# A change to a kernel

A Trainium2 kernel in Tile for eight cores. Each change is traced through the code before it is run; then its result is given, and at the end why.

## The inputs

The reference program's inputs, by name, type and shape, before any split over the cores:

~~~text
x: bfloat16 [1, 256, 512]
ctx_1024: bfloat16 [1, 25088, 512]
L0_xattn_Wq: bfloat16 [128, 512]
L0_xattn_bq: bfloat16 [128]
L0_xattn_Wk: bfloat16 [128, 512]
L0_xattn_bk: bfloat16 [128]
L0_xattn_Wv: bfloat16 [512, 512]
L0_xattn_bv: bfloat16 [512]
L0_attn_w_q: bfloat16 [1024, 512]
L0_attn_w_kv: bfloat16 [128, 512]
L0_attn_w_out: bfloat16 [512, 1024]
L0_attn_ln_g: bfloat16 [512]
L0_attn_ln_b: bfloat16 [512]
L0_attn_lno_g: bfloat16 [512]
L0_attn_lno_b: bfloat16 [512]
L0_ffn_gate_w: bfloat16 [512, 64]
L0_ffn_shared_gate_w: bfloat16 [512, 1]
L0_ffn_shared_gate_up_w: bfloat16 [512, 2048]
L0_ffn_shared_down_w: bfloat16 [1024, 512]
L0_ffn_expert_gate_up_w: bfloat16 [64, 512, 512]
L0_ffn_expert_down_w: bfloat16 [64, 256, 512]
~~~

## The kernel

This version passes the check below. Parts that the changes do not touch are left out, as marked.

~~~python
import math
import concourse.bass as bass
from concourse import mybir
from concourse.masks import make_identity
BF = mybir.dt.bfloat16
F32 = mybir.dt.float32
I32 = mybir.dt.int32
ACTF = mybir.ActivationFunctionType
ALU = mybir.AluOpType
ET = mybir.EngineType
AX = mybir.AxisListType
GROUPS = [list(range(8))]
CORES = ("core_a", "core_b", "hbm")
SL = 3136
EPS = 1e-5
CHUNKS = [(0, 256), (256, 256)] + [(512 + 512 * i, 512) for i in range(4)] + [(3072, 64), (2560, 512)]
KP_AT = {0: 2, 2: 3, 4: 4, 6: 5, 8: 6, 9: 7}
ROUNDS = 2
def input_shard_spec():
    return {
        "ctx_1024": (None, CORES, None),
        "L0_ffn_shared_down_w": (CORES, None),
    }
def kernel(tc, ins, outs):
    nc = tc.nc
    V, S, PE, G, SY = nc.vector, nc.scalar, nc.tensor, nc.gpsimd, nc.sync
# ... lines 27 to 30 left out
    def exchange(recv_tile, send_tile, how, pattern, stream, sizes=None):
        with tc.collective(replica_groups=GROUPS, shared_outs=[recv_tile], sems=1, stream=stream) as cc:
            (recv,) = cc.sems
            inc = cc.remote_dma_broadcast_einops(recv_tile, send_tile, remote_sem=recv, sizes=sizes, **{how: pattern})
            cc.wait_inc(recv, inc, acquire=[recv_tile])
# ... lines 36 to 39 left out
    ):
        wrm = W.tile([128, 512], BF, name="wrm")
        V.memset(wrm[:], 0.0)
        xn_ = [W.tile([128, 512], BF, name=f"xn{a}") for a in range(2)]
        for a in range(2):
            SY.dma_start(out=xn_[a][:], in_=x[a * 128 : a * 128 + 128, :])
        wk2 = W.tile([128, 2, 512], BF, name="wk2")
        S.dma_start(out=wk2[:, 1, :], in_=ins["L0_xattn_Wq"][:, :])
        S.dma_start(out=wk2[:, 0, :], in_=ins["L0_xattn_Wk"][:, :])
        dummy = W.tile([128, 2], F32, name="dummy")
        S.activation(dummy[:, 0:1], wrm[:, 0:1], ACTF.Sigmoid)
        cT = W.tile([128, 4, SL], BF, name="cT")
        cN = W.tile([128, 25, 512], BF, name="cN")
        def load_t(ci):
            s0, n = CHUNKS[ci]
            SY.dma_start_transpose(out=cT[:, :, s0 : s0 + n], in_=ctx[s0 : s0 + n, :])
        def load_n(ci):
            s0, n = CHUNKS[ci]
            t0, m = s0 // 128, n // 128
            if m:
                SY.dma_start(out=cN[:, t0 : t0 + m, :], in_=ctx[s0 : s0 + m * 128, :].rearrange("(a p) f -> p a f", p=128))
            else:
                SY.dma_start(out=cN[:n, t0, :], in_=ctx[s0 : s0 + n, :])
        load_n(0)
        rows = W.tile([2, 128], BF, name="rows")
# ... lines 65 to 72 left out
        wv2 = W.tile([128, 4, 512], BF, name="wv2")
        SY.dma_start(out=wv2[:], in_=ins["L0_xattn_Wv"].rearrange("(a p) f -> p a f", p=128))
        wkv2 = W.tile([128, 512], BF, name="wkv2")
        SY.dma_start(out=wkv2[:], in_=ins["L0_attn_w_kv"][:, :])
        wvT = W.tile([128, 5, 512], BF, name="wvT")
        bvb = W.tile([128, 512], BF, name="bvb")
        SY.dma_start(out=bvb[:], in_=ins["L0_xattn_bv"][:].partition_broadcast(128))
        wq2 = W.tile([128, 8, 512], BF, name="wq2")
# ... lines 81 to 84 left out
        xct = W.tile([128, 128], BF, name="xct")
        for c in range(4):
            SY.dma_start(out=xct[c * 32 : c * 32 + 32, :], in_=x[bass.ds(pid_sy * 32, 32), c * 128 : c * 128 + 128])
        gw = W.tile([128, 4, 65], BF, name="gw")
        SY.dma_start(out=gw[:, :, 0:64], in_=ins["L0_ffn_gate_w"].rearrange("(k p) e -> p k e", p=128))
        ident = W.tile([128, 128], BF, name="ident")
        make_identity(nc, ident[:])
        nhalf = W.tile([128, 2], F32, name="nhalf")
        G.memset(nhalf[:], -0.5)
        ip = W.tile([128, 1], I32, name="ip")
        G.iota(ip[:], pattern=[[0, 1]], base=0, channel_multiplier=1)
        r8 = W.tile([128, 8], F32, name="r8")
        G.iota(r8[:], pattern=[[1, 8]], base=0, channel_multiplier=0, allow_small_or_imprecise_dtypes=True)
        r256 = W.tile([128, 256], F32, name="r256")
        G.iota(r256[:], pattern=[[1, 256]], base=0, channel_multiplier=0, allow_small_or_imprecise_dtypes=True)
        sel0 = W.tile([16, 4, 4, 32], F32, name="sel0")
        G.iota(sel0[:], pattern=[[4, 4], [1, 4], [0, 32]], base=0, channel_multiplier=-1, allow_small_or_imprecise_dtypes=True)
        zacc = T.tile([128, 2, 256], F32, name="zacc")
        G.memset(zacc[:], 0.0)
        with tc.psum_pool(name="ps1", bufs=1, reuse_waits="tile") as PS:
            def warm(n):
                pw_ = PS.tile([128, 512], F32, name="pw_", tag="warm")
                for _ in range(n):
                    PE.matmul(pw_[:], lhsT=wrm[:, :128], rhs=wrm[:], start=True, stop=True)
            st = T.tile([128, 2, 6], F32, name="st")
            mv = T.tile([128, 2, 2], F32, name="mv")
            rs = [T.tile([128, 1], F32, name=f"rs{a}") for a in range(2)]
            xT = [T.tile([128, 4, 128], BF, name=f"xT{a}") for a in range(2)]
            qpT = T.tile([128, 256], BF, name="qpT")
            vecs = W.tile([128, 8], F32, name="vecs")
            bk, bq = vecs[:, 0:1], vecs[:, 1:2]
            wkqT = [W.tile([128, 4, 128], BF, name=f"wkqT{i}") for i in range(2)]
            wkT, wqT = wkqT
            kps = {}
            def kp_mm(ci):
                s0, n = CHUNKS[ci]
                kp = PS.tile([128, 512], F32, name="kp", tag="kp", bufs=2)
                for k in range(4):
                    PE.matmul(kp[:, :n], lhsT=wkT[:, k, :], rhs=cT[:, k, s0 : s0 + n], start=k == 0, stop=k == 3)
                return kp
            def kp_evac(ci, kp):
                n = CHUNKS[ci][1]
                kpT = T.tile([128, 512], BF, name="kpT", bufs=4)
                if ci < 2:
                    S.activation(kpT[:, :n], kp[:, :n], ACTF.Identity, bias=bk)
                else:
                    for h in range(0, n, 256):
                        e = min(h + 256, n)
                        V.tensor_scalar(out=kpT[:, h:e], in0=kp[:, h:e], scalar1=bk, scalar2=None, op0=ALU.add)
                kps[ci] = kpT
            def do_kp(ci):
                kp_evac(ci, kp_mm(ci))
            def turn(src, copy, dst, tag="z", bufs=3):
                pt = PS.tile([128, 4, 128], BF, name="pt", tag=tag, bufs=bufs)
                for k in range(4):
                    PE.transpose(pt[:, k, :], src[:, k * 128 : k * 128 + 128], ident[:])
                copy(dst, pt[:])
            def row_scale(a):
                V.bn_stats(out=st[:, a, :], in_=xn_[a][:])
                V.bn_aggr(out=mv[:, a, :], in_=st[:, a, :])
                V.tensor_scalar(out=rs[a][:], in0=mv[:, a, 1:2], scalar1=EPS, scalar2=None, op0=ALU.add)
                G.tensor_tensor(out=rs[a][:], in0=rs[a][:], in1=nhalf[:, 0:1], op=ALU.pow)
            warm(5)
            wqm = T.tile([128, 1], F32, name="wqm")
            wqj = T.tile([128, 512], BF, name="wqj")
            S.activation(wqj[:], wk2[:, 1, :], ACTF.Copy, scale=1.0 / 512, accum_out=wqm[:])
            row_scale(0)
            for a in range(2):
                turn(xn_[a], S.copy, xT[a][:], f"acc{a}", 1)
            wqc = T.tile([128, 512], BF, name="wqc")
            V.tensor_scalar(out=wqc[:], in0=wk2[:, 1, :], scalar1=wqm[:], scalar2=None, op0=ALU.subtract)
            row_scale(1)
            turn(wk2[:, 0, :], S.copy, wkT[:], "kp", 2)
            turn(wqc, V.tensor_copy, wqT[:])
            prow = PS.tile([128, 16], BF, name="prow", tag="kp", bufs=2)
            PE.transpose(prow[:, :2], rows[:, :], ident[:2, :2])
            S.copy(vecs[:, 0:2], prow[:, :2])
            turn(cN[:, 0, :], S.copy, cT[:, :, 0:128])
            turn(cN[:, 1, :], V.tensor_copy, cT[:, :, 128:256])
            qt = [T.tile([128, 128], BF, name=f"qt{a}") for a in range(2)]
            pq = [PS.tile([128, 128], F32, name="pq", tag=f"acc{a}") for a in range(2)]
# ... lines 166 to 171 left out
            pqt = PS.tile([128, 2, 128], BF, name="pqt", tag="z", bufs=3)
# ... lines 173 to 176 left out
            acc = [PS.tile([128, 512], F32, name="acc0", tag="acc0")]
            acc += [PS.tile([128, 256], F32, name=f"acc1{c}", tag=("acc1", "warm")[c]) for c in range(2)]
            sc = 1.0 / math.sqrt(128.0)
            units = []
            for ci, (s0, n) in enumerate(CHUNKS):
                for h in range(0, n, 256):
                    units.append((ci, h, [128, 128] if n - h >= 256 else [n - h]))
            def do_z(u):
                ci, h, tiles = units[u]
                p, nt = tiles[0], len(tiles)
                pz = PS.tile([128, 2, 256], F32, name="pz", tag="z", bufs=3)
                for t in range(nt):
                    PE.matmul(pz[:p, t, :], lhsT=kps[ci][:, h + t * 128 : h + t * 128 + p], rhs=qpT[:], start=True, stop=True)
                z = T.tile([128, 2, 256], BF, name="z", bufs=4)
                for t in range(nt) if u == 0 else [slice(0, nt)]:
                    S.activation(z[:p, t, :], pz[:p, t, :], ACTF.Sigmoid, scale=sc)
                return z
            ipf = W.tile([128, 2], F32, name="ipf")
            sel = W.tile([16, 4, 128], BF, name="sel")
            gct = W.tile([128, 4, 128], F32, name="gct")
            blk = W.tile([128, 4, 32], F32, name="blk")
            mask = W.tile([128, 2, 256], BF, name="mask")
            tri = W.tile([64, 64], BF, name="tri")
            jrow = W.tile([64, 8], F32, name="jrow")
            icol = W.tile([64, 1], BF, name="icol")
            ones = W.tile([128, 16], BF, name="ones")
            pidf = W.tile([128, 1], F32, name="pidf")
            pid_g = G.partition_id()
            G.tensor_copy(out=pidf[:], in_=r8[:, bass.ds(pid_g, 1)])
            def consts_a():
                ipm = W.tile([128, 1], I32, name="ipm")
# ... lines 208 to 219 left out
            def consts_b():
                thr = W.tile([128, 1], F32, name="thr")
                V.scalar_tensor_tensor(out=thr[:], in0=pidf[:], scalar=32.0, in1=ipf[:, 0:1], op0=ALU.mult, op1=ALU.add)
                for i in range(2):
                    V.tensor_scalar(out=mask[:, i, :], in0=r256[:], scalar1=thr[:], scalar2=-1e30, op0=ALU.is_gt, op1=ALU.mult)
            def consts_c():
                V.tensor_scalar(out=tri[:], in0=r256[:64, :64], scalar1=ipf[:64, 1:2], scalar2=None, op0=ALU.is_gt)
                V.tensor_scalar(out=jrow[:], in0=r8[:64, :], scalar1=8.0, scalar2=pidf[:64], op0=ALU.mult, op1=ALU.add)
                V.tensor_copy(out=icol[:], in_=ipf[:64, 1:2])
                V.tensor_scalar(out=sel[:], in0=sel0[:].rearrange("p i c t -> p i (c t)"), scalar1=0.0, scalar2=None, op0=ALU.is_equal)
            identf = W.tile([128, 128], F32, name="identf")
            own = W.tile([128, 2, 32], BF, name="own")
            epsc = W.tile([128, 2], F32, name="epsc")
            ones32 = W.tile([128, 32], BF, name="ones32")
            avg = W.tile([128, 128], BF, name="avg")
            def consts_f():
                V.memset(epsc[:, 0:1], 0.0)
                V.memset(epsc[:, 1:2], 128.0 * EPS)
                V.memset(ones32[:], 1.0)
                V.memset(avg[:], 1.0 / 512)
                V.tensor_scalar(out=identf[:], in0=r256[:, :128], scalar1=ipf[:, 1:2], scalar2=None, op0=ALU.is_equal)
                ipn = W.tile([128, 1], I32, name="ipn")
                V.tensor_single_scalar(ipn[:], ip[:], 15, op=ALU.bitwise_and)
                ipg = W.tile([128, 1], F32, name="ipg")
                V.tensor_copy(out=ipg[:], in_=ipn[:])
                for b in range(2):
                    V.tensor_scalar(out=own[:, b, :], in0=r256[:, :32], scalar1=-16.0 * b, scalar2=ipg[:], op0=ALU.add, op1=ALU.is_equal)
            gT = W.tile([128, 4], F32, name="gT")
            bT = W.tile([128, 4], BF, name="bT")
            sgc = W.tile([128, 4], BF, name="sgc")
            def consts_d():
                pr2 = PS.tile([128, 20], BF, name="pr2", tag="kp", bufs=2)
                PE.transpose(pr2[:], rows2[:], ident[:20, :20])
                S.activation(gT[:], pr2[:, 0:4], ACTF.Copy, scale=1.0 / math.sqrt(1.0 + EPS))
                S.copy(bT[:], pr2[:, 4:8])
                S.copy(sgc[:], pr2[:, 16:20])
            def consts_e():
                pgb = PS.tile([128, 4, 128], F32, name="pgb", tag="kp", bufs=2)
                for i in range(2, 4):
                    PE.matmul(pgb[:, i, :], lhsT=sel[:, i, :], rhs=rows2[:16, :], start=True, stop=True)
                S.copy(gct[:, 2:4, :], pgb[:, 2:4, :])
            rows2 = W.tile([20, 128], BF, name="rows2")
            def load_rows2():
                for i, nm in enumerate(("ln_g", "ln_b", "lno_g", "lno_b")):
                    G.dma_start(out=rows2[4 * i : 4 * i + 4, :], in_=ins["L0_attn_" + nm][:].rearrange("(o p) -> o p", o=4))
                G.dma_start(out=rows2[16:20, :], in_=ins["L0_ffn_shared_gate_w"].rearrange("(o p) u -> o (p u)", o=4))
            consts = {3: load_rows2, 4: consts_a, 5: consts_b, 6: consts_c, 7: consts_d, 8: consts_e}
            def accumulate(u, z, b, c, t):
                ci, h, tiles = units[u]
                ti = (CHUNKS[ci][0] + h) // 128 + t
                p = tiles[0]
                dst = acc[0][:, c * 256 : c * 256 + 256] if b == 0 else acc[1 + c][:]
                f0 = (2 * b + c) * 128
                PE.matmul(
                    dst, lhsT=cN[:p, ti, f0 : f0 + 128], rhs=z[:p, t, :], start=ti == 0 and (b == 1 or c == 0), stop=ti == 23, skip_group_check=True
                )
            zs = {0: do_z(0)}
            held = []
            for u, (ci, h, tiles) in enumerate(units):
# ... lines 279 to 289 left out
                if u + 2 < len(units):
                    for t in range(nt):
                        for c in range(2):
                            accumulate(u, zs[u], 1, c, t)
                else:
                    held += [(u, t) for t in range(nt)]
                V.tensor_tensor(out=zacc[:p, :nt, :], in0=zacc[:p, :nt, :], in1=zs[u][:p, :nt, :], op=ALU.add)
# ... lines 297 to 303 left out
            a1a = T.tile([128, 8, 3, 32], BF, name="a1a")
            a1b_ = T.tile([128, 4096], BF, name="a1b_", tag="awo")
            a1b = a1b_[:, :512].rearrange("p (s k t) -> p s k t", s=8, k=2)
            S.copy(a1a[:, :, 0:2, :], acc[0][:].rearrange("p (k s t) -> p s k t", k=2, s=8))
            V.tensor_tensor(
                out=a1a[:, :, 2, :],
# ... lines 310 to 313 left out
            V.tensor_copy(out=a1b[:, :, 0, :], in_=acc[1][:].rearrange("p (s t) -> p s t", s=8))
            S.copy(a1b[:, :, 1, :], acc[2][:].rearrange("p (s t) -> p s t", s=8))
        b1a = T.tile([128, 8, 3, 32], BF, name="b1a")
        exchange(b1a[:], a1a[:], "rearrange", "R p S k t -> S p R k t", "e1a")
        b1b = T.tile([128, 8, 2, 32], BF, name="b1b")
        exchange(b1b[:], a1b, "rearrange", "R p S k t -> S p R k t", "e1b")
        wo2 = T.tile([128, 4, 1024], BF, name="wo2", tag="awo")
# ... lines 321 to 323 left out
        kvb = T.tile([128, 1024 + 512], BF, name="kvb", tag="kvb")
        kvm = kvb[:, :64].rearrange("p (t n) -> p t n", t=2)
        blkm = blk[:].rearrange("p c t -> p (c t)")
        def square_sum(src, sums, share):
            sq = T.tile([128, 128], F32, name="sq", bufs=2)
            V.tensor_tensor_reduce(out=sq[:], in0=src, in1=src, scale=1.0, scalar=128.0 * share, op0=ALU.mult, op1=ALU.add, accum_out=sums[:, 1:2])
        def rsqrt(ps, floor, meanwhile):
            nv = T.tile([128, 1], F32, name="nv_", bufs=2)
            V.tensor_scalar(out=nv[:], in0=ps[:, 0:1], scalar1=ps[:, 0:1], scalar2=ps[:, 1:2], op0=ALU.mult, op1=ALU.subtract)
            r = T.tile([128, 1], F32, name="r_", bufs=3)
            v = T.tile([128, 1], F32, name="v_", bufs=2)
            V.tensor_scalar(out=v[:], in0=nv[:], scalar1=-1.0, scalar2=floor, op0=ALU.mult, op1=ALU.max)
            G.tensor_tensor(out=r[:], in0=v[:], in1=nhalf[:, 0:1], op=ALU.pow)
            meanwhile()
            return r[:]
        with tc.psum_pool(name="ps2", bufs=1, reuse_waits="tile") as PS:
            psims = [PS.tile([128, 2, 256], F32, name="psim", tag="sim", bufs=2) for _ in range(2)]
            pwm = PS.tile([128, 512], F32, name="pwm")
            def fill(*cols):
                for n in cols:
                    PE.matmul(pwm[:, :n], lhsT=wrm[:, :128], rhs=wrm[:, :n], start=True, stop=True)
            def put_mask(par):
                PE.matmul(psims[par][:].rearrange("p h n -> p (h n)"), lhsT=ident[:], rhs=mask[:].rearrange("p h n -> p (h n)"), start=True, stop=False, skip_group_check=True)
            def wv_t(j, copy):
                tp = PS.tile([128, 2, 512], BF, name="tp", tag="tr", bufs=3)
                for i in range(2):
                    for a in range(4):
                        PE.transpose(tp[:, i, a * 128 : a * 128 + 128], wv2[:, a, (2 * j + i) * 128 : (2 * j + i) * 128 + 128], ident[:])
                copy(wvT[:, 2 * j : 2 * j + 2, :], tp[:])
            wq2T = W.tile([128, 4, 1024], BF, name="wq2T")
            def wq_mm(a0, tp, ks):
                for k in ks:
                    for a in range(2):
                        PE.transpose(tp[:, k, a * 128 : a * 128 + 128], wq2[:, a0 + a, k * 128 : k * 128 + 128], ident[:])
            def wq_t(a0, copy):
                tp = PS.tile([128, 4, 256], BF, name="tp", tag="tr", bufs=3)
                wq_mm(a0, tp, range(4))
                copy(wq2T[:, :, a0 * 128 : a0 * 128 + 256], tp[:])
            wo2T = W.tile([128, 8, 512], BF, name="wo2T")
            def wo_mm(hp):
                tp = PS.tile([128, 2, 512], BF, name="tp", tag="tr", bufs=3)
                for j in range(2):
                    for c in range(4):
                        PE.transpose(tp[:, j, c * 128 : c * 128 + 128], wo2[:, c, (hp + j) * 128 : (hp + j) * 128 + 128], ident[:])
                return tp
            def wo_t(hp, copy):
                copy(wo2T[:, hp : hp + 2, :], wo_mm(hp)[:])
            wv_t(0, V.tensor_copy)
            wv_t(1, S.copy)
            wkvd = W.tile([128, 4, 2, 2, 64], BF, name="wkvd")
            tk = PS.tile([128, 4, 128], BF, name="tk", tag="tr", bufs=3)
# ... lines 375 to 378 left out
            xcT = T.tile([128, 4, 32], BF, name="xcT")
            pxt = PS.tile([128, 128], BF, name="pxt", tag="small", bufs=2)
            PE.transpose(pxt[:], xct[:], ident[:])
            V.tensor_copy(out=xcT[:].rearrange("p k t -> p (k t)"), in_=pxt[:])
            wq_t(0, S.copy)
            pgs = PS.tile([128, 64], F32, name="pgs", tag="small", bufs=2)
            for c in range(4):
                PE.matmul(pgs[c * 32 : c * 32 + 32, :], lhsT=ones32[:], rhs=gw[:, c, 0:64], start=True, stop=True, tile_position=(0, c * 32), skip_group_check=True)
            gsum = T.tile([128, 64], BF, name="gsum")
            G.tensor_copy(out=gw[:, :, 64], in_=sgc[:])
            V.tensor_scalar(out=gsum[:], in0=pgs[:], scalar1=-512.0, scalar2=None, op0=ALU.mult)
            tT = T.tile([128, 5, 32], BF, name="tT")
            pra = PS.tile([128, 96], F32, name="pra", tag="small", bufs=2)
            for r in range(8):
                PE.matmul(pra[:], lhsT=ident[:], rhs=b1a[:, r].rearrange("p k t -> p (k t)"), start=r == 0, stop=r == 7)
            prb = PS.tile([128, 64], F32, name="prb", tag="small", bufs=2)
# ... lines 395 to 397 left out
            def wv_rows(k, c):
                return bvb[:, c * 128 : c * 128 + 128] if k == 2 else wvT[:, k - (k > 2), c * 128 : c * 128 + 128]
            pvT = PS.tile([128, 4, 32], F32, name="pvT", tag="small", bufs=2)
            def project(ks):
                for k in ks:
                    for c in range(4):
                        PE.matmul(pvT[:, c, :], lhsT=wv_rows(k, c), rhs=tT[:, k, :], start=k == 0 and c == 0, stop=k == 4, skip_group_check=True)
            tq = PS.tile([128, 4, 256], BF, name="tp", tag="tr", bufs=3)
            wq_mm(2, tq, (0, 1))
            project((0, 1, 2))
            wq_mm(2, tq, (2, 3))
            S.copy(wq2T[:, :, 256:512], tq[:])
            V.tensor_copy(out=tT[:, 3:5].rearrange("p k t -> p (k t)"), in_=prb[:])
            project((3, 4))
            x1f = T.tile([128, 4, 32], BF, name="x1f")
            V.tensor_tensor(out=x1f[:], in0=pvT[:], in1=xcT[:], op=ALU.add)
            wq_t(4, S.copy)
            pmean = PS.tile([128, 32], F32, name="pmean", tag="tr", bufs=3)
            pst = PS.tile([32, 2], F32, name="pst", tag="small", bufs=2)
            sqf = T.tile([128, 4, 32], BF, name="sqf")
# ... lines 418 to 423 left out
            xc1 = T.tile([128, 4, 32], F32, name="xc1")
            V.tensor_tensor(out=xc1[:], in0=x1f[:], in1=pmean[:].unsqueeze(1).to_broadcast([128, 4, 32]), op=ALU.subtract)
            two = EPS * EPS / (1.0 + EPS)
            nv = T.tile([32, 1], F32, name="nv")
            V.tensor_scalar(out=nv[:], in0=pst[:, 0:1], scalar1=pst[:, 0:1], scalar2=pst[:, 1:2], op0=ALU.mult, op1=ALU.subtract)
            vv = T.tile([32, 1], F32, name="vv")
            V.tensor_scalar(out=vv[:], in0=nv[:], scalar1=-1.0, scalar2=two, op0=ALU.mult, op1=ALU.max)
            r1 = T.tile([32, 1], F32, name="r1")
            G.tensor_tensor(out=r1[:], in0=vv[:], in1=nhalf[:32, 0:1], op=ALU.pow)
            wq_t(6, S.copy)
            put_mask(0)
            xq = T.tile([128, 4, 33], BF, name="xq")
            V.tensor_tensor(out=xq[:, :, 0:32], in0=xc1[:], in1=gT[:].unsqueeze(2).to_broadcast([128, 4, 32]), op=ALU.mult)
            V.tensor_copy(out=xq[:, :, 32], in_=bT[:])
            pkv = PS.tile([128, 2, 33], F32, name="pkv", tag="small", bufs=2)
# ... lines 439 to 441 left out
            kvf = T.tile([128, 2, 33], F32, name="kvf")
            V.tensor_copy(out=kvf[:], in_=pkv[:])
            cv = kvf[:, 1, 32:33]
            pq2 = PS.tile([128, 8, 33], F32, name="pq2", tag="tr", bufs=3)
            def queries(hps):
                for hp in hps:
                    for k in range(4):
                        PE.matmul(pq2[:, hp, :], lhsT=wq2T[:, k, hp * 128 : hp * 128 + 128], rhs=xq[:, k, :], start=k == 0, stop=k == 3)
            queries(range(3))
            rt = PS.tile([128, 32], F32, name="rt", tag="small", bufs=2)
# ... lines 452 to 454 left out
            kva = T.tile([128, 8, 2, 32], BF, name="kva")
            exchange(kva[:], kvm, "repeat", "R p t n -> S p R t n", "e2")
            sgd = T.tile([128, 1024 + 512], BF, name="sgd", tag="kvb")
            sgu = sgd[:, :1024].rearrange("p (k g i) -> p k g i", k=4, g=2)
            sdn = sgd[:, 1024:]
            SY.dma_start(out=sdn, in_=ins["L0_ffn_shared_down_w"][:, :])
            sg_src = ins["L0_ffn_shared_gate_up_w"].rearrange("(k p) (g i) -> p k g i", p=128, g=2)
            for gi in range(2):
                SY.dma_start(out=sgu[:, :, gi, :], in_=sg_src[:, :, gi, bass.ds(pid_sy * 128, 128)])
            rts = T.tile([128, 32], F32, name="rts")
            V.tensor_scalar(out=rts[:], in0=rt[:], scalar1=1.0 / 64, scalar2=None, op0=ALU.mult)
            q2f = T.tile([128, 8, 32], F32, name="q2f")
            V.tensor_tensor(out=q2f[:], in0=pq2[:, :, 0:32], in1=rts[:].unsqueeze(1).to_broadcast([128, 8, 32]), op=ALU.mult)
            q2T = T.tile([128, 8, 32], BF, name="q2T")
            V.scalar_tensor_tensor(out=q2T[:], in0=pq2[:, :, 32:33].to_broadcast([128, 8, 32]), scalar=1.0 / 64, in1=q2f[:], op0=ALU.mult, op1=ALU.add)
            put_mask(1)
            tpl = wo_mm(0)
            S.copy(wo2T[:, 0:2, :], tpl[:])
            vT = T.tile([64, 8, 32], BF, name="vT")
            G.tensor_copy(out=vT[:], in_=kva[:64, :, 1, :])
            pm = T.tile([128, 4, 256], BF, name="pm")
            nm = T.tile([128, 4], F32, name="nm")
            sm = T.tile([128, 4], F32, name="sm")
            rc = T.tile([128, 4], F32, name="rc")
            pn = T.tile([128, 4, 256], BF, name="pn")
            for par in range(2):
                b0 = par * 64
                for half in range(2):
                    PE.matmul(
                        psims[par][:, half, :],
                        lhsT=q2T[b0 : b0 + 64, half * 4 : half * 4 + 4, :].rearrange("p h t -> p (h t)"),
                        rhs=kva[b0 : b0 + 64, :, 0, :],
                        start=False,
                        stop=half == 1,
                        skip_group_check=True,
                    )
            pv = PS.tile([128, 128], F32, name="pv", tag="small", bufs=2)
            for k in range(5):
                for c in range(4):
                    PE.matmul(pv[c * 32 : c * 32 + 32, :], lhsT=tT[:, k, :], rhs=wv_rows(k, c), start=k == 0, stop=k == 4, tile_position=(0, c * 32), skip_group_check=True)
            v2 = T.tile([128, 2, 64], BF, name="v2")
            pvt = PS.tile([128, 2, 64], BF, name="pvt", tag="tr", bufs=3)
# ... lines 497 to 504 left out
            x1 = T.tile([128, 128], F32, name="x1")
            V.tensor_tensor(out=x1[:], in0=pv[:], in1=xct[:], op=ALU.add)
            x1b = T.tile([128, 128], F32, name="x1b")
            G.tensor_tensor(out=x1b[:], in0=x1[:], in1=gct[:, 3, :], op=ALU.add)
            V.tensor_copy(out=v2[:], in_=pvt[:])
            for hp in (2, 4, 6):
                wo_t(hp, S.copy)
            ps2 = PS.tile([128, 2], F32, name="lnps", tag="small", bufs=2)
            PE.matmul(ps2[:], lhsT=blkm, rhs=epsc[:], start=True, stop=False, skip_group_check=True)
            pT = [T.tile([128, 2, 256], BF, name=f"pT{par}") for par in range(2)]
            ppts = []
            for par in range(2):
                ppt = PS.tile([128, 2, 2, 128], BF, name="ppt", tag="sim", bufs=2)
# ... lines 518 to 523 left out
            sb = T.tile([128, 1], F32, name="sb")
# ... lines 525 to 527 left out
            po0 = PS.tile([128, 256], F32, name="po0", tag="sim", bufs=2)
            for par in range(2):
                for j in range(2):
                    PE.matmul(po0[par * 64 : par * 64 + 64, :], lhsT=v2[:, j, :], rhs=pT[par][:, j, :], start=j == 0, stop=j == 1)
            oT = T.tile([128, 8, 32], BF, name="oT")
            V.tensor_scalar(out=oT[:].rearrange("p h t -> p (h t)"), in0=po0[:], scalar1=cv, scalar2=None, op0=ALU.add)
            psb = PS.tile([128, 2], F32, name="psb", tag="small", bufs=2)
            PE.matmul(psb[:, 0:1], lhsT=blkm, rhs=sb[:], start=True, stop=True)
            xu = T.tile([128, 128], F32, name="xu")
            V.tensor_scalar(out=xu[:], in0=x1b[:], scalar1=psb[:, 0:1], scalar2=None, op0=ALU.subtract)
            fill(256)
            xub = T.tile([128, 128], BF, name="xub")
            V.tensor_copy(out=xub[:], in_=xu[:])
            pa = PS.tile([128, 4, 32], F32, name="pa", tag="small", bufs=2)
            for hp in range(8):
                for c in range(4):
                    PE.matmul(
                        pa[:, c, :], lhsT=wo2T[:, hp, c * 128 : c * 128 + 128], rhs=oT[:, hp, :], start=hp == 0 and c == 0, stop=hp == 7, skip_group_check=True
                    )
            fill(512, 256)
            at = T.tile([128, 128], BF, name="at")
            V.tensor_copy(out=at[:], in_=pa[:].rearrange("p c t -> p (c t)"))
            pats = [PS.tile([128, 128], BF, name="pat2", tag="tr", bufs=3) for _ in range(2)]
            for p in pats:
                PE.transpose(p[:], at[:], ident[:])
            fill(512, 384)
            ao = T.tile([128, 128], F32, name="ao")
            sm2 = T.tile([128, 2], F32, name="sm2")
            asq = T.tile([128, 128], F32, name="asq")
            V.tensor_scalar(out=ao[:], in0=pats[0][:], scalar1=1.0, scalar2=0.0, op0=ALU.mult, op1=ALU.add, accum_out=sm2[:, 0:1])
            S.activation(asq[:], pats[1][:], ACTF.Square, accum_out=sm2[:, 1:2])
            PE.matmul(ps2[:], lhsT=blkm, rhs=sm2[:], start=False, stop=True, skip_group_check=True)
            xgb = T.tile([128, 128], BF, name="xgb")
            sg2 = T.tile([128, 1], F32, name="sg2")
            pse = PS.tile([128, 1], F32, name="pse", tag="small", bufs=2)
            ps3 = PS.tile([128, 1], F32, name="lnps", tag="small", bufs=2)
            hg = T.tile([128, 4, 32], BF, name="hg")
            mt = T.tile([128, 32], BF, name="mt")
            plc = PS.tile([32, 64], F32, name="plc", tag="sim", bufs=2)
            def turn(src):
                pht = PS.tile([128, 128], BF, name="pht", tag="tr", bufs=3)
                PE.transpose(pht[:], src[:], ident[:])
                return pht
            def center2():
                V.scalar_tensor_tensor(out=xgb[:], in0=ao[:], scalar=ps2[:, 0:1], in1=gct[:, 2, :], op0=ALU.subtract, op1=ALU.mult, accum_out=sg2[:])
                pgt = turn(xgb)
                PE.matmul(pse[:], lhsT=blkm, rhs=sg2[:], start=True, stop=True)
                fill(256)
                V.tensor_copy(out=hg[:].rearrange("p k t -> p (k t)"), in_=pgt[:])
                V.tensor_scalar(out=mt[:], in0=blk[:, 0, :], scalar1=pse[:], scalar2=None, op0=ALU.mult)
                for k in range(4):
                    PE.matmul(plc[:], lhsT=hg[:, k, :], rhs=gw[:, k, 0:64], start=k == 0, stop=False)
                PE.matmul(plc[:], lhsT=mt[:], rhs=gsum[:], start=False, stop=True)
                fill(512)
            phu = turn(xub)
            hu = T.tile([128, 4, 32], BF, name="hu")
            S.copy(hu[:].rearrange("p k t -> p (k t)"), phu[:])
            fill(512)
            PE.matmul(ps3[:], lhsT=blkm, rhs=epsc[:, 1:2], start=True, stop=False, skip_group_check=True)
            plu = PS.tile([32, 64], F32, name="plu", tag="sim", bufs=2)
            for k in range(4):
                PE.matmul(plu[:], lhsT=hu[:, k, :], rhs=gw[:, k, 0:64], start=k == 0, stop=k == 3)
            lu = T.tile([32, 64], F32, name="lu")
            S.copy(lu[:], plu[:])
            fill(256)
            rstd2 = rsqrt(ps2, EPS, center2)
            xc = T.tile([128, 128], F32, name="xc")
            V.scalar_tensor_tensor(out=xc[:], in0=xgb[:], scalar=rstd2, in1=xu[:], op0=ALU.mult, op1=ALU.add)
            xsq = T.tile([128, 128], F32, name="xsq")
            s3 = T.tile([128, 1], F32, name="s3")
            S.activation(xsq[:], xc[:], ACTF.Square, accum_out=s3[:])
            ls = T.tile([32, 64], F32, name="ls")
            V.scalar_tensor_tensor(out=ls[:], in0=plc[:], scalar=rstd2[:32], in1=lu[:], op0=ALU.mult, op1=ALU.add)
            m8 = T.tile([32, 8], F32, name="m8")
            V.max(out=m8[:], in_=ls[:])
            PE.matmul(ps3[:], lhsT=blkm, rhs=s3[:], start=False, stop=True, skip_group_check=True)
            m3 = T.tile([128, 1], F32, name="m3")
            V.tensor_scalar(out=m3[:], in0=pse[:], scalar1=rstd2, scalar2=None, op0=ALU.mult)
            mk = T.tile([32, 64], BF, name="mk")
            V.tensor_scalar(out=mk[:], in0=ls[:], scalar1=m8[:, 7:8], scalar2=None, op0=ALU.is_ge)
            nv3 = T.tile([128, 1], F32, name="nv3")
            V.tensor_scalar(out=nv3[:], in0=m3[:], scalar1=m3[:], scalar2=ps3[:], op0=ALU.mult, op1=ALU.subtract)
            v3 = T.tile([128, 1], F32, name="v3")
            V.tensor_scalar(out=v3[:], in0=nv3[:], scalar1=-1.0, scalar2=EPS, op0=ALU.mult, op1=ALU.max)
            rstd3 = T.tile([128, 1], F32, name="rstd3")
            G.tensor_tensor(out=rstd3[:], in0=v3[:], in1=nhalf[:, 0:1], op=ALU.pow)
            fill(512, 512, 512, 512, 512)
            ma = T.tile([32, 8, 64], BF, name="ma")
            exchange(ma[:], mk[:], "repeat", "R p e -> S p R e", "e3c")
            hn = T.tile([128, 128], BF, name="hn")
            V.tensor_scalar(out=hn[:], in0=xc[:], scalar1=m3[:], scalar2=rstd3[:], op0=ALU.subtract, op1=ALU.mult)
        with tc.psum_pool(name="ps3", bufs=1, reuse_waits="tile") as PS:
            def hc(k):
                return hT[:, :, k, :].rearrange("p r (b t) -> p b r t", b=2)
            yac = [PS.tile([128, 512], F32, name=f"yac{b}") for b in range(2)]
            def fill(*cols):
                for n in cols:
                    PE.matmul(yac[1][:, :n], lhsT=wrm[:, :128], rhs=wrm[:, :n], start=True, stop=True)
            on = T.tile([64, 1], BF, name="on")
            pc = PS.tile([64, 16], F32, name="pc", tag="wb", bufs=2)
            for r in range(8):
                PE.matmul(pc[:, 0:1], lhsT=ma[:, r, :], rhs=ones[:32, 0:1], start=r == 0, stop=r == 7)
            V.tensor_scalar(out=on[:], in0=pc[:, 0:1], scalar1=0.0, scalar2=None, op0=ALU.is_gt)
            hm = T.tile([128, 4, 32], BF, name="hm")
            pht = PS.tile([128, 128], BF, name="pht", tag="wb", bufs=2)
            PE.transpose(pht[:], hn[:], ident[:])
            PE.matmul(pc[:, 1:2], lhsT=tri[:], rhs=on[:], start=True, stop=True)
            S.copy(hm[:].rearrange("p k t -> p (k t)"), pht[:])
            oh = T.tile([64, 8], BF, name="oh")
            V.scalar_tensor_tensor(out=oh[:], in0=jrow[:], scalar=pc[:, 1:2], in1=on[:, 0:1].to_broadcast([64, 8]), op0=ALU.is_equal, op1=ALU.mult)
            hT = T.tile([128, 8, 4, 32], BF, name="hT")
            exchange(hT[:], hm[:], "repeat", "R p k t -> S p R k t", "e3")
            fill(384)
            PE.matmul(pc[0:1, 2:10], lhsT=icol[:], rhs=oh[:], start=True, stop=True)
            PE.matmul(pc[0:1, 10:11], lhsT=on[:], rhs=ones[:64, 0:1], start=True, stop=True)
            pl = PS.tile([32, 65], F32, name="pl", tag="wb", bufs=2)
            for k in range(4):
                PE.matmul(pl[:], lhsT=hm[:, k, :], rhs=gw[:, k, :], start=k == 0, stop=k == 3)
            idx = T.tile([1, 9], I32, name="idx")
            V.tensor_copy(out=idx[:], in_=pc[0:1, 2:11])
            nm8 = T.tile([32, 1], F32, name="nm8")
            V.reduce_max(out=nm8[:], in_=pl[:, 0:64], axis=AX.X, negate=True)
            ex = T.tile([32, 64], F32, name="ex")
            S.activation(ex[:], pl[:, 0:64], ACTF.Exp, bias=nm8[:])
            th = T.tile([32, 1], F32, name="th")
            S.activation(th[:], pl[:, 64:65], ACTF.Tanh, scale=0.5)
            S.activation(dummy[:, 0:1], nhalf[:, 0:1], ACTF.Silu)
            fill(512, 512, 256)
            def sg_mm(p, g, ks):
                for k in ks:
                    PE.matmul(p[:].rearrange("p (b r t) -> p b r t", b=2, r=8), lhsT=sgu[:, k, g, :], rhs=hc(k), start=k == 0, stop=k == 3)
            sg_g = PS.tile([128, 256], F32, name="ga", tag="ga", bufs=2)
            sg_u = PS.tile([128, 256], F32, name="ua", tag="ua", bufs=2)
            sg_mm(sg_g, 0, range(4))
            em = T.tile([32, 64], F32, name="em")
            ws = T.tile([32, 1], F32, name="ws")
            V.scalar_tensor_tensor(out=em[:], in0=ex[:], scalar=1.0, in1=mk[:], op0=ALU.mult, op1=ALU.mult, accum_out=ws[:])
            wr = T.tile([32, 1], F32, name="wr")
            V.reciprocal(out=wr[:], in_=ws[:])
            wt = T.tile([32, 65], BF, name="wt")
            V.tensor_scalar(out=wt[:, 0:64], in0=em[:], scalar1=wr[:], scalar2=None, op0=ALU.mult)
            V.tensor_scalar(out=wt[:, 64:65], in0=th[:], scalar1=0.5, scalar2=0.5, op0=ALU.mult, op1=ALU.add)
            pwt = PS.tile([65, 32], BF, name="pwt", tag="wb", bufs=2)
            PE.transpose(pwt[:], wt[:], ident[:32, :32])
            sg_mm(sg_u, 1, range(4))
            wm = T.tile([65, 32], BF, name="wm")
            V.tensor_copy(out=wm[:], in_=pwt[:])
            x2 = T.tile([128, 128], F32, name="x2")
            V.scalar_tensor_tensor(out=x2[:], in0=xgb[:], scalar=rstd2, in1=x1b[:], op0=ALU.mult, op1=ALU.add)
            wT = T.tile([65, 8, 32], BF, name="wT")
            exchange(wT[:], wm[:], "repeat", "R p t -> S p R t", "e3w")
            sgs = T.tile([128, 256], BF, name="sgs")
            S.activation(sgs[:], sg_g[:], ACTF.Silu)
            acu = T.tile([128, 256], BF, name="acu")
            V.tensor_tensor(out=acu[:], in0=sg_u[:], in1=sgs[:], op=ALU.mult)
            act_s = T.tile([128, 256], BF, name="act_s")
            eg = [W.tile([128, 4, 512], BF, name=f"eg{j}") for j in range(ROUNDS + 1)]
            ed = [W.tile([128, 2, 512], BF, name=f"ed{j}") for j in range(ROUNDS + 1)]
            def expert_id(j):
                return nc.values_load(
                    idx[0:1, j : j + 1], engines=[ET.SP], min_val=0, max_val=63, skip_runtime_bounds_check_because="the sum of one expert's number or of none"
                )
            def load_gu(j, e, k0, k1):
                src = egw[bass.ds(e, 1), :, :].rearrange("o (k p) f -> p (o k) f", p=128)
                SY.dma_start(out=eg[min(j, ROUNDS)][:, k0:k1, :], in_=src[:, k0:k1, :])
            def load_down(j, e):
                SY.dma_start(out=ed[min(j, ROUNDS)][:], in_=edw[bass.ds(e, 1), :, :].rearrange("o (k p) f -> p (o k) f", p=128))
            es = [expert_id(0)]
            for k in (0, 1):
                load_gu(0, es[0], k, k + 1)
            load_gu(0, es[0], 2, 4)
            for j in range(1, ROUNDS):
                es.append(expert_id(j))
                load_gu(j, es[j], 0, 4)
            for j in range(ROUNDS):
                load_down(j, es[j])
            def down(wsel, act, first=False, last=False):
                for b in range(2):
                    PE.matmul(yac[b][:], lhsT=act[:, b * 128 : b * 128 + 128], rhs=wsel, start=first, stop=last, skip_group_check=True)
            def glu(pg, pu, wbc, name="act"):
                sg = T.tile([128, 256], BF, name="sg", bufs=3)
                S.activation(sg[:], pg[:], ACTF.Silu)
                up = T.tile([128, 256], BF, name="up", bufs=3)
                V.tensor_tensor(out=up[:], in0=pu[:], in1=wbc[:], op=ALU.mult)
                act = T.tile([128, 256], BF, name=name, bufs=5)
                V.tensor_tensor(out=act[:], in0=sg[:], in1=up[:], op=ALU.mult)
                return act
            wbs = {}
            def weights(j):
                pw = PS.tile([128, 256], F32, name="pw", tag="wb", bufs=2)
                PE.matmul(pw[:].rearrange("p (b r t) -> p b r t", b=2, r=8), lhsT=oh[:, j : j + 1].to_broadcast([64, 128]), rhs=wT[:64].rearrange("e r (b t) -> e b r t", b=2), start=True, stop=True)
                wb = T.tile([128, 256], BF, name=f"wb{min(j, ROUNDS)}")
                S.copy(wb[:], pw[:])
                wbs[j] = wb
            def experts(j, name="act", between=None):
                slot = min(j, ROUNDS)
                cols = [(ic * 128 + o) for ic in range(2) for o in (0, 256)]
                ps = [PS.tile([128, 256], F32, name=n, tag=n, bufs=2) for n in ("ga", "ua", "ga", "ua")]
                order = [(k, g) for g in range(4) for k in range(4)]
                if between:
                    order = [(k, g) for k in (0, 1) for g in range(4)] + [(k, g) for g in range(4) for k in (2, 3)]
                for i, (k, g) in enumerate(order):
                    if between and i == 8:
                        between()
                    PE.matmul(ps[g][:].rearrange("p (b r t) -> p b r t", b=2, r=8), lhsT=eg[slot][:, k, cols[g] : cols[g] + 128], rhs=hc(k), start=k == 0, stop=k == 3)
                return [(ed[slot][:, ic, :], glu(ps[2 * ic], ps[2 * ic + 1], wbs[j], name)) for ic in range(2)]
            def gates():
                psg = PS.tile([128, 256], F32, name="psg", tag="wb", bufs=2)
                PE.matmul(psg[:].rearrange("p (b r t) -> p b r t", b=2, r=8), lhsT=ident[:65, 64:65].to_broadcast([65, 128]), rhs=wT[:].rearrange("e r (b t) -> e b r t", b=2), start=True, stop=True)
                V.tensor_tensor(out=act_s[:], in0=psg[:], in1=acu[:], op=ALU.mult)
                weights(0)
            a4 = [T.tile([128, 512], BF, name=f"a4{b}") for b in range(2)]
            def more(j):
                with tc.If(n_on > 8 * j):
                    e = expert_id(j)
                    load_gu(j, e, 0, 4)
                    load_down(j, e)
                    weights(j)
                    for p in experts(j, "actx"):
                        down(*p)
                    if j < 7:
                        more(j + 1)
            pend = experts(0, between=gates)
            down(sdn, act_s, first=True)
            for j in range(1, ROUNDS):
                weights(j)
                pend += experts(j)
            for p in pend[:-1]:
                down(*p)
            n_on = nc.values_load(idx[0:1, 8:9], min_val=0, max_val=64)
            more(ROUNDS)
            down(*pend[-1], last=True)
            S.copy(a4[0][:], yac[0][:])
            V.tensor_copy(out=a4[1][:], in_=yac[1][:])
        b4 = [T.tile([128, 512], BF, name=f"b4{b}") for b in range(2)]
        for b in range(2):
            exchange(b4[b][:], a4[b][:], "rearrange", "R (S t) f -> S (R t) f", f"e4{b}")
        om = [T.tile([32, 256], BF, name=f"om{h}") for h in range(2)]
        with tc.psum_pool(name="ps4", bufs=1, reuse_waits="tile") as PS:
            pf = [PS.tile([32, 2, 128], F32, name=f"pf{h}") for h in range(2)]
            for c in range(4):
                PE.matmul(pf[c // 2][:, c % 2, :], lhsT=identf[:, c * 32 : c * 32 + 32], rhs=x2[:], start=c % 2 == 0, stop=False, skip_group_check=True)
            for b in range(2):
                for h in range(2):
                    PE.matmul(
                        pf[h][:].rearrange("p c f -> p (c f)"), lhsT=own[:, b, :], rhs=b4[b][:, h * 256 : h * 256 + 256], start=False, stop=b == 1, skip_group_check=True
                    )
            V.tensor_copy(out=om[0][:], in_=pf[0][:].rearrange("p c f -> p (c f)"))
            S.copy(om[1][:], pf[1][:].rearrange("p c f -> p (c f)"))
        oa = [T.tile([32, 8, 256], BF, name=f"oa{h}") for h in range(2)]
        for h in range(2):
            exchange(oa[h][:], om[h][:], "repeat", "R p f -> S p R f", f"e5{h}")
        dst = outs[0][0].rearrange("(r t) f -> t r f", t=32)
        for h in range(2):
            (SY, S)[h].dma_start(out=dst[:, :, h * 256 : h * 256 + 256], in_=oa[h][:])
~~~

## The check

Each version is built for the chip and then run in the instruction-level simulator with its race detector on. The run must end, and the outputs must be finite and agree with the reference within bounds. A version can fail by a data race, a semaphore race, a deadlock, NaN or inf, wrong values, a read of memory that it has not written, or a refusal by the build. The simulator fills memory that was never written with NaN and refuses most reads of bytes that still belong to an earlier tile. Tile gives a tile its slot at its first write; tiles of one tag take their slots in the order in which the code first writes them, while other ready work may be reordered; a deadlock over slots is found when the kernel is built. The race detector takes semaphore waits and drains, with what follows from them, as order. Queue order serves between TensorE's matmuls and transposes, except in the row-tile case below; on another engine it does not order a compute instruction's write after an earlier compute instruction's read, whatever the distance. It also counts as data races, when nothing orders them, two engines on one PSUM bank and 32-partition quadrant, reads included; two matmuls from different row tiles of one tiling mode into one bank and quadrant; and two Pool instructions in which different Q7 cores both read or both write the same 16 partitions, the cores being counted from each operand's start partition. A wait on an engine's compute instruction covers its earlier compute instructions. Most reads of SBUF or PSUM bytes last written under another tensor's name are refused, padding included.

## Change 1, to the kernel above

~~~diff
--- before.py
+++ after.py
@@ -619,10 +619,11 @@
         with tc.psum_pool(name="ps3", bufs=1, reuse_waits="tile") as PS:
             def hc(k):
                 return hT[:, :, k, :].rearrange("p r (b t) -> p b r t", b=2)
-            yac = [PS.tile([128, 512], F32, name=f"yac{b}") for b in range(2)]
+            yac = [[PS.tile([128, 256], F32, name=f"yac{b}{c}") for c in range(2)] for b in range(2)]
             def fill(*cols):
                 for n in cols:
-                    PE.matmul(yac[1][:, :n], lhsT=wrm[:, :128], rhs=wrm[:, :n], start=True, stop=True)
+                    for m in range(0, n, 256):
+                        PE.matmul(yac[1][1][:, : min(256, n - m)], lhsT=wrm[:, :128], rhs=wrm[:, : min(256, n - m)], start=True, stop=True)
             on = T.tile([64, 1], BF, name="on")
             pc = PS.tile([64, 16], F32, name="pc", tag="wb", bufs=2)
             for r in range(8):
@@ -703,7 +704,10 @@
                 load_down(j, es[j])
             def down(wsel, act, first=False, last=False):
                 for b in range(2):
-                    PE.matmul(yac[b][:], lhsT=act[:, b * 128 : b * 128 + 128], rhs=wsel, start=first, stop=last, skip_group_check=True)
+                    for c in range(2):
+                        PE.matmul(
+                            yac[b][c][:], lhsT=act[:, b * 128 : b * 128 + 128], rhs=wsel[:, c * 256 : c * 256 + 256], start=first, stop=last, skip_group_check=True
+                        )
             def glu(pg, pu, wbc, name="act"):
                 sg = T.tile([128, 256], BF, name="sg", bufs=3)
                 S.activation(sg[:], pg[:], ACTF.Silu)
@@ -757,8 +761,9 @@
             n_on = nc.values_load(idx[0:1, 8:9], min_val=0, max_val=64)
             more(ROUNDS)
             down(*pend[-1], last=True)
-            S.copy(a4[0][:], yac[0][:])
-            V.tensor_copy(out=a4[1][:], in_=yac[1][:])
+            for b in range(2):
+                S.copy(a4[b][:, 0:256], yac[b][0][:])
+                V.tensor_copy(out=a4[b][:, 256:512], in_=yac[b][1][:])
         b4 = [T.tile([128, 512], BF, name=f"b4{b}") for b in range(2)]
         for b in range(2):
             exchange(b4[b][:], a4[b][:], "rearrange", "R (S t) f -> S (R t) f", f"e4{b}")
~~~

### Trace

1. The diff, in order.
   - Hunk 1: `yac` goes from two PSUM tiles `[128, 512]` F32, named `yac0` and `yac1`, to four tiles `[128, 256]` F32, named `yac00`, `yac01`, `yac10` and `yac11`, in pool `ps3`. `fill` now writes `yac[1][1]` in pieces of at most 256 columns.
   - Hunk 2: `down` issues four matmuls per call in place of two, with `wsel[:, c * 256 : c * 256 + 256]` as the moving operand.
   - Hunk 3: evacuation into `a4[b]` is split by column half, ScalarE taking the lower half and VectorE the upper half of each `b`.
   - No collective semaphore, DMA or SBUF tile size changes.

2. Names and tags of the four tiles. The call is `PS.tile([128, 256], F32, name=f"yac{b}{c}")`, with no `tag` and no `bufs`. The pool is opened with `bufs=1`. In the old code `yac0` and `yac1` had to be two simultaneous tiles, since both accumulate through all of `down`. The tag therefore follows the name, and each of the four new names is a tag of its own with one slot. Were the tag shared instead, four live accumulators would have one slot, which is no better.

3. `fill`, by hand.
   - `fill(384)`: m=0 gives width min(256, 384)=256; m=256 gives min(256, 128)=128. Both lie in `yac11[:, :256]`.
   - `fill(512, 512, 256)`: pairs 256+256, 256+256, then 256. The last trip is m=0, width 256.
   - `wrm` is `[128, 512]` and zeroed by `V.memset(wrm[:], 0.0)`, so the operand slices are in bounds and written. Every piece has `start=True, stop=True`, so nothing accumulates from one to the next. The shapes agree.

4. `down`, by hand. For the first call, `down(sdn, act_s, first=True)`, `sdn = sgd[:, 1024:]` is 512 wide.
   - b=0, c=0 reads columns 0:256 into `yac00`; c=1 reads 256:512 into `yac01`.
   - b=1 does the same with `act[:, 128:256]` into `yac10` and `yac11`.
   - The middle calls pass `ed[slot][:, ic, :]`, again 512 wide, with start and stop both False. The last call, `down(*pend[-1], last=True)`, sets stop.

   Could a `start=True` on one half clear the written bits of the other? The PSUM page of the Trainium skill states that `first_mm` clears the bits of a whole 2 KiB bank on the quadrants written. With c=0 and c=1 in different banks there is no overlap. In one shared bank the second start would clear the bits of the first half, whose later matmuls would overwrite and lose the shared expert's term. Which of these holds depends on how tiles map to banks, taken up in step 7.

5. Does `fill` disturb the accumulation in `yac11`? All `fill` calls in this block stand before `down(sdn, act_s, first=True)`, and the last is `fill(512, 512, 256)`, ahead of `sg_mm`. All these writes are TensorE writes on the same tile with full 128-row operands, so no row tiles differ, and the first `down` starts afresh. The wrm zeros leave no residue: closed by `start=first` being True on that call.

6. Evacuation. For b=0, ScalarE reads `yac00` into `a4[0][:, 0:256]` while VectorE reads `yac01` into `a4[0][:, 256:512]`. For b=1 the pair is `yac10` and `yac11`.
   - SBUF side: the two engines write disjoint columns, and the 512 columns of each `a4[b]` are fully written before `exchange(b4[b][:], a4[b][:], ...)`.
   - PSUM side: two engines on one bank and quadrant collide when nothing orders them, so for the two reads to overlap, this too needs different banks for the tiles that ScalarE reads and those that VectorE reads. Given separate banks, ScalarE and VectorE never meet. Tile's dependency on the last `down` covers each read.
   - Legality: both engines may read F32 PSUM, and the outputs are BF in SBUF.

7. Bank count of `ps3`. The pool rule is that a PSUM tile is padded to one bank, and two live tiles never share one. A `[128, 256]` F32 tile is 1024 bytes per partition, padded to 2048. The tags printed for this pool are:
   - `wb`, `bufs=2` (`pc`, `pht`, `pl`, `pwt`, `pw`, `psg`): 2 banks.
   - `ga`, `bufs=2` (`sg_g` and the expert gates): 2 banks.
   - `ua`, `bufs=2`: 2 banks.
   - `yac0`, `yac1` before: 2 banks, total 8 × 2 KiB = 16 KiB.
   - `yac00`, `yac01`, `yac10`, `yac11` after: 4 banks, total 10 × 2 KiB = 20 KiB.

   The PSUM page gives 8 banks of 2 KiB per partition, 16 KiB in all. The new pool asks for 4 KiB more.

8. Is the padding real in this kernel? The other pools serve as a test of the count.
   - `ps1`: `warm` 1, `kp` 2, `acc0` 1, `acc1` 1, `z` 3, which is 8.
   - `ps2`: `sim` 2, `pwm` 1, `tr` 3, `small` 2, which is 8.

   Both come to exactly eight banks, with tiny tiles such as `pst` `[32, 2]` placed under shared tags. That agrees with a bank per slot.

9. Could lifetimes spare the two banks? Pools do not overlap in the source: `ps2` ends before `ps3` opens, so nothing is lent from there. Within `ps3`, `experts` holds two `ga` and two `ua` tiles at once, the four accumulators stay live from the first `down` to evacuation, and `weights(j)` writes a `wb` tile during that span. That is 4 + 4 + 1 = 9 tiles even before the second `wb` slot, so counting only live tiles does not bring the need within eight for the later expert rounds.

10. Weighing. Operands, shapes, fill order and the evacuation split all close. The bank demand does not: ten banks against eight, on every schedule, and met during building before any instruction runs. Packing two halves into one bank, the only other placement, would lead to the cleared bits of step 4 and the collision of step 6, but the padding rule excludes it. The omitted lines and `consts_a` do not bear on this pool's printed tags. The forecast is that the build refuses the kernel for lack of PSUM space in `ps3`.

Verdict before the run: the build refuses it (chance of passing: 3 in 100).

### Result

The version was refused by the build.

~~~text
ValueError: Not enough space for pool "ps3" with 20 kb per partition, max_allocated=0 in MemoryType.PSUM. There was 8 banks left
Pool allocated at kernel.py:715
~~~

## Trying a fix

Step 7 found it: "ps3" needs "20 kb", ten banks, while "8 banks left" names all that exist; two must go. One bank per column half, holding both `b`, supplies that and keeps each engine on its own bank; only `b == 0` may start.

~~~diff
--- before.py
+++ after.py
@@ -620,9 +620,9 @@
             def hc(k):
                 return hT[:, :, k, :].rearrange("p r (b t) -> p b r t", b=2)
-            yac = [[PS.tile([128, 256], F32, name=f"yac{b}{c}") for c in range(2)] for b in range(2)]
+            yac = [PS.tile([128, 2, 256], F32, name=f"yac{c}") for c in range(2)]
             def fill(*cols):
                 for n in cols:
                     for m in range(0, n, 256):
-                        PE.matmul(yac[1][1][:, : min(256, n - m)], lhsT=wrm[:, :128], rhs=wrm[:, : min(256, n - m)], start=True, stop=True)
+                        PE.matmul(yac[1][:, 0, : min(256, n - m)], lhsT=wrm[:, :128], rhs=wrm[:, : min(256, n - m)], start=True, stop=True)
             on = T.tile([64, 1], BF, name="on")
             pc = PS.tile([64, 16], F32, name="pc", tag="wb", bufs=2)
@@ -707,5 +707,5 @@
                     for c in range(2):
                         PE.matmul(
-                            yac[b][c][:], lhsT=act[:, b * 128 : b * 128 + 128], rhs=wsel[:, c * 256 : c * 256 + 256], start=first, stop=last, skip_group_check=True
+                            yac[c][:, b, :], lhsT=act[:, b * 128 : b * 128 + 128], rhs=wsel[:, c * 256 : c * 256 + 256], start=first and b == 0, stop=last, skip_group_check=True
                         )
             def glu(pg, pu, wbc, name="act"):
@@ -763,6 +763,6 @@
             down(*pend[-1], last=True)
             for b in range(2):
-                S.copy(a4[b][:, 0:256], yac[b][0][:])
-                V.tensor_copy(out=a4[b][:, 256:512], in_=yac[b][1][:])
+                S.copy(a4[b][:, 0:256], yac[0][:, b, :])
+                V.tensor_copy(out=a4[b][:, 256:512], in_=yac[1][:, b, :])
         b4 = [T.tile([128, 512], BF, name=f"b4{b}") for b in range(2)]
         for b in range(2):
~~~

The pool falls to two banks each for `wb`, `ga`, `ua` and the accumulators: eight, 16 KiB. The new risk is shared written bits: `b == 0` clears a bank and `b == 1` overwrites there, as `pvT` already does by column block. `fill` writes the half that `b == 0` starts, so it stays ahead. ScalarE and VectorE read different banks, and Tile serializes them against the last `down`. The remaining doubt is small. Chance of passing: 91 in 100.

The patched version passed the check.

The run confirms that the pool now fits and that the halves packed by `b` keep their sums under one start per bank; the patched version was not run on a chip. The patch cures the fault and keeps the split between ScalarE and VectorE. It gives up a bank for each `b`: a read of a `b == 0` half can no longer overlap the last `b == 1` matmul into the same bank. Placing `fill` in half 0 was not tested alone.

## Why change 1 failed

The deciding rule is Tile's: every PSUM slot takes whole banks, one for a tile of up to 2 KiB per partition, and a tile without a tag has its name as its tag. Halving the columns of a tile that fits one bank therefore frees nothing. The eight banks are in the PSUM page of the Trainium skill. Before the change two full-bank accumulators stood beside six banks of tagged slots, which filled the pool exactly.

On a chip. The build refuses this version, so no program exists and nothing reaches a chip.

The trace in hindsight. The forecast was right, and step 7's count decided it. Step 8's recount of `ps1` and `ps2` is also right at eight each.

Step 9 is false in "That is 4 + 4 + 1 = 9 tiles even before the second `wb` slot, so counting only live tiles does not bring the need within eight": nothing printed shows that all nine must be live together. A `ga` or `ua` slot is free once `glu` has read it, and the later rounds fill these tiles one after another. The refusal came from the pool's reserved slots, not from lifetimes.

Step 10 is false in "Packing two halves into one bank, the only other placement, would lead to the cleared bits of step 4 and the collision of step 6". The patched version packs the two `b` of one column half into one tile, starts only at `b == 0`, and gives each bank a single reading engine; it passed.

The clearing in step 4 and the collision in step 6, for halves that share a bank and each start or are read by different engines, were not run.

To carry over. When a change splits a PSUM tile into smaller named tiles, recount the pool as the sum over tags of slots, each rounded up to whole 2 KiB banks, against the banks left, here eight.
